# A change to a kernel

A Trainium2 kernel in raw Bass. Each change is traced through the code before it is run; then its result is given, and at the end why.

## The inputs

From the reference program:

~~~python
kernel_name = 'mk_gps_d1_gnn_r8_3ffd64'
~~~

The reference program's inputs, by name, type and shape:

~~~text
x: float32 [6250, 256]
src: int32 [106250]
dst: int32 [106250]
edge_weight: float32 [106250]
L0_gnn_weight: float32 [256, 256]
L0_mix_Wqkv: float32 [1536, 256]
L0_mix_Wout: float32 [256, 512]
L0_mix_bout: float32 [256]
L0_ffn_gate_w: float32 [256, 16]
L0_ffn_gate_b: float32 [16]
L0_ffn_w1: float32 [16, 256, 512]
L0_ffn_b1: float32 [16, 512]
L0_ffn_w2: float32 [16, 512, 256]
L0_ffn_b2: float32 [16, 256]
L0_ffn_gamma: float32 [256]
L0_ffn_beta: float32 [256]
~~~

## The kernel

This version passes the check below. Parts that the changes do not touch are left out, as marked.

~~~python
from contextlib import ExitStack
import concourse.bass as bass
from concourse import mybir
F32 = mybir.dt.float32
I32 = mybir.dt.int32
U32 = mybir.dt.uint32
ALU = mybir.AluOpType
ACT = mybir.ActivationFunctionType
AX = mybir.AxisListType
P = 128
N = 6250
D = 256
KD = D // P
CH = 7
NC = 7
NT = NC * CH
NP = NT * P
PADDED = NP - N
HEADS, DH = 8, 64
# ... lines 20 to 23 left out
GT = 3
WIN = 4
W = P // WIN
BT = GT * WIN
TILES = -(-EDGES // P)
NB = -(-TILES // BT)
NG = NB * WIN
ET = NB * BT
# ... lines 32 to 34 left out
E, F = 16, 512
FC = F // P
TS = 128
W1ROW = KD * F + FC
W2ROW = FC * D
W2BROW = W2ROW + D
PT = (0, 14, 26, 35, 42, NT)
NPART = len(PT) - 1
MOST = max(b - a for a, b in zip(PT, PT[1:]))
ROWS_OF = [min(N, PT[p + 1] * P) - PT[p] * P for p in range(NPART)]
NPOS = [(2 * n + E * (TS - 1)) // TS for n in ROWS_OF]
SURE = [-(-2 * n // TS) for n in ROWS_OF]
POS0 = [sum(NPOS[:p]) for p in range(NPART + 1)]
NPOSITIONS = POS0[NPART]
PART = [max(p for p in range(NPART) if PT[p] <= q) for q in range(NT)]
XROWS = [max(NPOS[i::2]) * TS + 2 * P for i in range(2)]
# ... lines 51 to 59 stand in the diff
def complete(q):
# ... lines 61 to 130 stand in the diff
MIXES = [w[1] for w in ORDER if w[0] == "mix"]
GATES = [w[1] for w in ORDER if w[0] == "gate"]
FINS = [w[1] for w in ORDER if w[0] == "fin1"]
MIX_AT = {q: n for n, q in enumerate(q for g in MIXES for q in range(*GROUPS[g]))}
GATE_AT = {q: n for n, q in enumerate(q for g in GATES for q in range(*GROUPS[g]))}
_AT = {w[:2]: n for n, w in enumerate(ORDER)}
GATES_BEFORE = [sum(b - a for o, (a, b) in enumerate(GROUPS) if _AT["gate", o] < _AT["mix", g]) for g in range(len(GROUPS))]
MIXES_BEFORE = [sum(b - a for o, (a, b) in enumerate(GROUPS) if _AT["mix", o] < _AT["gate", g]) for g in range(len(GROUPS))]
FIN_AT = {q: n for n, q in enumerate(q for f in FINS for q in range(*FIN[f]))}
assert MIXES == GATES == list(range(len(GROUPS)))
assert [w[1:] for w in ORDER if w[0] == "moe"] == [(p, j) for p in range(NPART) for j in range(NPOS[p])]
assert sorted(FIN_AT) == list(range(NT)) and FINS == [w[1] for w in ORDER if w[0] == "fin2"]
assert [w[1] for s in POOL_AFTER for w in s if w[0] == "pick"] == FINS
assert [w[1] for s in POOL_AFTER for w in s if w[0] == "scatter"] == list(range(NPART))
TURNS = [("kv", q) for q in range(NT)]
for _w in ORDER:
    if _w[0] in ("mix", "gate"):
        TURNS += [(_w[0], q) for q in range(*GROUPS[_w[1]])]
    if _w[0] == "rank":
# ... lines 150 to 161 stand in the diff
    return sum(g % XB == s for g in range(POS0[p + 1]))
def gps_layer(nc, x, src, dst, first_dst, edge_w, gnn_w, wkv, wq, wout, bout, gate_w, gate_b,
              w1b, w2b, gamma, beta, out):
    table = nc.dram_tensor("normed_rows", (NP, D), F32, kind="Internal").ap()
    xs = [nc.dram_tensor(f"rows_by_slot{i}", (XROWS[i], D), F32, kind="Internal").ap() for i in range(2)]
    ys = [nc.dram_tensor(f"results_by_slot{i}", (NPOS[i] * TS + (2 * P if i == NPART - 1 else 0), D), F32, kind="Internal").ap() for i in range(NPART)]
    with ExitStack() as ctx:
        def sb(name, shape, dt=F32):
            return ctx.enter_context(nc.sbuf_tensor(name, shape, dt))
        def sem(name):
            return ctx.enter_context(nc.semaphore(name))
        def sems(name, n):
            return [sem(f"{name}{i}") for i in range(n)]
        X2 = sb("X2", [P, NT, D])
        aggT = sb("aggT", [P, KD, NP])
        ring = sb("ring", [P, 2 * BT, D])
        S = [sb(f"S{i}", [P, BT, W]) for i in range(2)]
# ... lines 179 to 181 left out
        gnn_sb = sb("gnn_sb", [P, KD, D])
        M = sb("M", [P, KD, D])
        KV_ROOM = KD * 2 * INNER + 2 * NJ * D + NJ * P + 3 * 2 * INNER
        MOE_ROOM = WB * (W1ROW + W2BROW) + 2 * (FC * TS + KD * TS) + XB * D
        room = sb("room", [P, max(KV_ROOM, MOE_ROOM)])
        def carve(space):
            at = [0]
            def take(*shape):
                n = 1
                for k in shape:
                    n *= k
                at[0] += n
                assert at[0] <= space.shape[1]
                piece = space[:, at[0] - n:at[0]]
                return piece if len(shape) == 1 else piece.rearrange("p (a b) -> p a b", a=shape[0])
            return take
        take = carve(room[:, :])
        wkv_sb = take(KD, 2 * INNER)
        wq_sb = take(NJ, D)
        wout_sb = take(NJ, D)
        bd = take(NJ, P)
        sq = take(2 * INNER)
        T1 = sq.rearrange("p (a b) -> p a b", a=NJ)
        ks = [take(INNER) for _ in range(2)]
        vs = [take(INNER) for _ in range(2)]
        take = carve(room[:, :])
        w1_sb = [take(W1ROW) for _ in range(WB)]
        w2_sb = [take(W2BROW) for _ in range(WB)]
        hT = [take(FC, TS) for _ in range(2)]
# ... lines 211 to 227 stand in the diff
        upper = sb("upper", [P, P])
        gate_sb = sb("gate_sb", [P, KD, 96])
        bout_b = sb("bout_b", [P, D])
        gamma_b = sb("gamma_b", [P, D])
        beta_b = sb("beta_b", [P, D])
        gb_b = sb("gb_b", [P, E])
        logits = sb("logits", [P, MG, E])
        top8 = sb("top8", [P, MG, 8])
        top8_i = sb("top8_i", [P, MG, 8], U32)
        top = sb("top", [P, 2, NT])
        bn = sb("bn", [P, CH, 6])
        mv = sb("mv", [P, NT, 2])
        rstd = sb("rstd", [P, NT])
        nmr = sb("nmr", [P, NT])
        f_bn = sb("f_bn", [P, FG, 6])
        f_mv = sb("f_mv", [P, FG, 2])
        f_r = sb("f_r", [P, FG])
# ... lines 245 to 248 left out
        slot_f = sb("slot_f", [P, 2, NT])
        prob = sb("prob", [P, 2, NT])
        slot_i = sb("slot_i", [P, 2, NT], I32)
        etab = sb("etab", [1, NPOSITIONS], I32)
        taken = sb("taken", [1, NPOSITIONS], I32)
        fresh = sb("fresh", [1, NPOSITIONS], I32)
        small = sb("small", [P, 144])
# ... lines 256 to 265 stand in the diff
        base_b = flat[:, 2 * NG + NB:2 * NG + 2 * NB]
        ahead_w = flat[:, 2 * NG + 2 * NB:3 * NG + 2 * NB]
        gen_room = ring[:, GT:, :].rearrange("p a d -> p (a d)")
        iota_gen = gen_room[:, 0:GW]
# ... lines 270 to 274 left out
        rps = [ps[:, 2, i * E * MOST:(i + 1) * E * MOST] for i in range(2)]
# ... lines 276 to 280 left out
        xgps = ps[:, 6, 0:KD * TS]
# ... lines 282 to 287 left out
        x_in = sems("x_in", NC + 1)
# ... lines 289 to 298 left out
        gen_gathered = sems("gen_gathered", GT)
# ... lines 300 to 303 left out
        gathered = sems("gathered", 2)
# ... lines 305 to 320 left out
        k_scaled = sem("k_scaled")
        dots_done = sem("dots_done")
        bd_done = sem("bd_done")
        t1_done = sem("t1_done")
        t1_copied = sem("t1_copied")
        m_done = sem("m_done")
        m_copied = sem("m_copied")
        x_again = sems("x_again", MG)
        x_biased = sem("x_biased")
        mixed = sem("mixed")
        x2_done = sem("x2_done")
        y_bn = sem("y_bn")
        y_stats = sem("y_stats")
        y_std = sem("y_std")
        y_recip = sem("y_recip")
        y_rstd = sem("y_rstd")
        y_normed = sem("y_normed")
        gated = sem("gated")
        logit_done = sem("logit_done")
        exp_in = sem("exp_in")
        exp_done = sem("exp_done")
# ... lines 342 to 348 stand in the diff
        w1_in = sems("w1_in", WB)
        w2_in = sems("w2_in", WB)
        l1_done = sem("l1_done")
        relu_done = sem("relu_done")
# ... lines 353 to 360 stand in the diff
        f_stats = sem("f_stats")
        f_std = sem("f_std")
# ... lines 363 to 369 stand in the diff
        def after_turn_used(eng, n):
            m = n - 2
            while m >= 0 and TURNS[m][0] == "rank":
                m -= 2
            if m >= 0:
                kind, q = TURNS[m]
                if kind == "kv":
                    eng.wait_ge(kv_done, q + 1)
                elif kind == "mix":
                    eng.wait_ge(mixed, MIX_AT[q] + 1)
                else:
                    eng.wait_ge(gated, GATE_AT[q] + 1)
        def where_taken(eng, p, j, work, done):
            g = POS0[p] + j
            if j < SURE[p]:
                work()
                return
            some = eng.value_load(taken[0:1, g:g + 1], min_val=0, max_val=1)
            with eng.If(some > 0):
                work()
# ... lines 390 to 392 left out
        def run(stages, slot):
            for stage in SLOTS[slot]:
                if stage[0] in stages:
                    stages[stage[0]](*stage[1:])
# ... lines 397 to 405 left out
        def _(sp):
            sp.dma_start(X2[:, 0:2, :], rows_of(x, 0, 2)).then_inc(x_in[0], 16)
            sp.dma_start(X2[:, 2:CH, :], rows_of(x, 2, CH - 2)).then_inc(x_in[NC], 16)
            for o, i in TABLES:
                sp.dma_start(o, i).then_inc(tables_in, 16)
            for c in range(1, NC):
                sp.dma_start(X2[:, c * CH:(c + 1) * CH, :], rows_of(x, c * CH, CH)).then_inc(x_in[c], 16)
            for o, i in CONSTS:
                sp.dma_start(o, i).then_inc(consts_in, 16)
            for c in range(NC):
                sp.wait_ge(normed, ACT_ROWS * (c + 1))
                sp.wait_ge(dve_normed, c + 1)
                sp.dma_start(rows_of(table, c * CH, CH), X2[:, c * CH:(c + 1) * CH, :]).then_inc(table_out, 16)
            for o, i in LATER:
                sp.dma_start(o, i).then_inc(later_in, 16)
            sp.wait_ge(table_out, 16 * NC)
            sp.wait_ge(flag_ready, 1)
            bad = sp.value_load(flag[0:1, 0:1], min_val=0, max_val=P)
            with sp.If(bad > 0):
                with sp.Fori(0, NG) as g:
                    sp.wait_ge(gen_done, g * NW + 1)
                    sp.dma_start(idx_gen[:, :], src[:, bass.ds(g * GT, GT)]).then_inc(gen_idx_in, 16)
            def load_rows(p, j):
                if j < NPOS[p]:
                    g = POS0[p] + j
                    after(sp, xg_turned, g - XB + 1)
                    sp.dma_start(xg[g % XB], xs[p % 2][j * TS:(j + 1) * TS, :]).then_inc(xg_in[g % XB], 16)
            def load_weights(p, j):
                if j >= NPOS[p]:
                    return
                g, s = POS0[p] + j, (POS0[p] + j) % WB
                def load():
                    e = sp.value_load(etab[0:1, g:g + 1], min_val=0, max_val=E - 1)
                    after(sp, relu_done, g - WB + 1)
                    sp.dma_start(w1_sb[s], w1b[bass.ds(e, 1)].rearrange("a p w -> (a p) w")).then_inc(w1_in[s], 16)
                    after(sp, y_done, g - WB + 1)
                    sp.dma_start(w2_sb[s], w2b[bass.ds(e, 1)].rearrange("a p w -> (a p) w")).then_inc(w2_in[s], 16)
# ... lines 443 to 445 left out
                new = sp.value_load(fresh[0:1, g:g + 1], min_val=0, max_val=1)
                with sp.If(new > 0):
                    load()
                with sp.Else():
                    sp.wait_ge(w1_in[s], 16 * (g // WB))
                    sp.sem_inc(w1_in[s], 16)
                    sp.wait_ge(w2_in[s], 16 * (g // WB))
                    sp.sem_inc(w2_in[s], 16)
            def moe(p, j):
# ... lines 455 to 462 stand in the diff
                    load_rows(p, 2)
                load_rows(p, j + 3)
                load_weights(p, j + 2)
            def store(f):
# ... lines 467 to 475 stand in the diff
            pool.memset(ones[:], 1.0).then_inc(pool_consts, 1)
            pool.memset(eps_t[:], EPS).then_inc(pool_consts, 1)
            pool.memset(aggT[:, :, :], 0.0).then_inc(pool_consts, 1)
            pool.memset(bd, 0.0).then_inc(pool_consts, 1)
            pool.memset(zeros, 0.0).then_inc(pool_consts, 1)
# ... lines 481 to 489 left out
            ends = [b for b in range(1, NB) if begun(b) != begun(b - 1)] + [NB]
# ... lines 491 to 496 left out
            with pool.If(bad > 0):
                with pool.Fori(0, NG) as g:
                    pool.wait_ge(gen_idx_in, 16 * (g + 1))
                    pool.sem_inc(pool_past)
                    for t in range(GT):
                        pool.indirect_dma_start(
                            out=ring[:, t, :], out_offset=None, in_=table,
                            in_offset=bass.IndirectOffsetOnAxis(ap=idx_gen[:, t:t + 1], axis=0),
                        ).then_inc(gen_gathered[t], 16)
                pool.wait_ge(gen_done, NG * NW + 1)
            def scatter(p):
                pool.wait_ge(slots_done, p + 1)
                pool.wait_ge(y_normed, GATE_AT[PT[p + 1] - 1] + 1)
                if p == 0:
                    pool.wait_ge(zero_out, 16 * 3)
# ... lines 512 to 529 stand in the diff
                        pool.indirect_dma_start(
                            out=pk[i][k][:, n, :], out_offset=None, in_=ys[p],
                            in_offset=bass.IndirectOffsetOnAxis(ap=slot_i[:, k, q:q + 1], axis=0),
                        ).then_inc(picked[i], 16)
            pool.wait_ge(consts_in, 16 * len(CONSTS))
            for b in range(NB):
                after(pool, batch_done, b - 1)
                for m in range(min(BT, TILES - b * BT)):
                    pool.indirect_dma_start(
                        out=ring[:, b % 2 * BT + m, :], out_offset=None, in_=table,
                        in_offset=bass.IndirectOffsetOnAxis(ap=src_sb[:, b * BT + m:b * BT + m + 1], axis=0),
                    ).then_inc(gathered[b % 2], 16)
                for stage in POOL_AFTER[b]:
                    {"scatter": scatter, "pick": pick}[stage[0]](stage[1])
            for stage in POOL_AFTER[NB]:
                {"scatter": scatter, "pick": pick}[stage[0]](stage[1])
        @block.scalar
        def _(act):
            act.wait_ge(pool_consts, 2)
            for c in range(NC):
                act.wait_ge(stats_done, c + 1)
                act.activation(rstd[:, c * CH:(c + 1) * CH], mv[:, c * CH:(c + 1) * CH, 1], ACT.Sqrt,
                               bias=eps_t[:]).then_inc(std_done, 1)
                act.wait_ge(rstd_done, c + 1)
                for q in range(c * CH, c * CH + ACT_ROWS):
                    act.activation(X2[:, q, :], X2[:, q, :], ACT.Identity, bias=nmr[:, q:q + 1],
                                   scale=rstd[:, q:q + 1]).then_inc(normed, 1)
# ... lines 557 to 562 left out
            def zero_rows(t, rows):
                act.dma_start(t.rearrange("(p a) d -> p a d", p=P),
                              zeros.unsqueeze(1).to_broadcast([P, rows // P, D])).then_inc(zero_out, 16)
            def root(q):
                act.wait_ge(kv_var_done, q + 1)
                act.activation(kv_var[q % 2][:, :], kv_var[q % 2][:, :], ACT.Sqrt, bias=eps_t[:],
                               scale=1.0 / DH).then_inc(kv_std_done, 1)
            def kv(q):
                if q == 0:
                    copy_turned("kv", 0)
                if q + 1 < NT:
                    copy_turned("kv", q + 1)
# ... lines 575 to 577 left out
                after(act, kv_var_done, q)
                act.activation(sq, wide[q % 2], ACT.Square).then_inc(kv_squared, 1)
                after(act, dots_done, q - 1)
# ... lines 581 to 583 left out
                if q == 10:
                    zero_rows(ys[NPART - 1][DUMMY:, :], 2 * P)
            def mid(_):
                root(NT - 1)
                act.wait_ge(t1_done, 1)
                act.copy(T1, wide[0].rearrange("p (j d) -> p j d", j=NJ)).then_inc(t1_copied, 1)
                act.wait_ge(m_done, 1)
                act.copy(M[:, :, :], wide[1][:, 0:KD * D].rearrange("p (k d) -> p k d", k=KD)).then_inc(m_copied, 1)
            def mix(g):
                for i, q in enumerate(range(*GROUPS[g])):
                    copy_turned("mix", q)
                    act.dma_start(X2[:, q, :], x[q * P:(q + 1) * P, :]).then_inc(x_again[i], 16)
            def gate(g):
                a, b = GROUPS[g]
                act.wait_ge(y_stats, g + 1)
# ... lines 599 to 607 stand in the diff
                    if q + 1 < b:
                        row(q + 1)
                    copy_turned("gate", q)
            def rank(p):
                nt = PT[p + 1] - PT[p]
                act.wait_ge(exp_in, p + 1)
                p1 = prob[:, 1, PT[p]:PT[p + 1]]
                act.activation(p1, p1, ACT.Exp).then_inc(exp_done, 1)
                act.wait_ge(turned, TURN_AT["rank", p] + 1)
                act.copy(before_me[:, 0:E * nt], rps[0][:, 0:E * nt])
                act.copy(tot[:, 0:E * nt], rps[1][:, 0:E * nt]).then_inc(turn_copied, 1)
            def xg_copy(g):
                act.wait_ge(xg_turned, g + 1)
                after(act, l1_done, g - 1)
                act.copy(xgT[g % 2], xgps.rearrange("p (k t) -> p k t", k=KD)).then_inc(xg_copied, 1)
# ... lines 623 to 626 left out
            def moe(p, j):
# ... lines 628 to 631 left out
                if j + 1 < NPOS[p]:
                    xg_copy(g + 1)
                def relu():
                    act.wait_ge(l1_done, g + 1)
                    after(act, l2_done, g - 1)
                    for f in range(FC):
                        r = act.activation(hT[s][:, f, :], hps[:, f * TS:(f + 1) * TS], ACT.Relu,
                                           bias=w1_sb[g % WB][:, KD * F + f:KD * F + f + 1])
                    r.then_inc(relu_done, 1)
                where_taken(act, p, j, relu, relu_done)
                if j:
# ... lines 643 to 654 stand in the diff
                act.activation(f_r[:, 0:n], f_mv[:, 0:n, 1], ACT.Sqrt, bias=eps_t[:]).then_inc(f_std, 1)
            for b in range(NB + 1):
                if b < NB:
# ... lines 658 to 665 stand in the diff
                for j in range(CH):
                    if j == 0:
                        dve.wait_ge(x_in[c], 16)
                    if c == 0 and j == 2:
                        dve.wait_ge(x_in[NC], 16)
                    dve.bn_stats(bn[:, j, :], X2[:, c * CH + j, :])
# ... lines 672 to 675 left out
            def scale_chunk(c):
                cols = slice(c * CH, (c + 1) * CH)
                dve.wait_ge(std_done, c + 1)
                dve.reciprocal(rstd[:, cols], rstd[:, cols])
                dve.drain()
                dve.scalar_tensor_tensor(out=nmr[:, cols], in0=mv[:, cols, 0], scalar=-1.0, in1=rstd[:, cols],
                                         op0=ALU.mult, op1=ALU.mult)
                dve.drain().then_inc(rstd_done, 1)
                for q in range(c * CH + ACT_ROWS, (c + 1) * CH):
                    ins = dve.tensor_scalar(X2[:, q, :], X2[:, q, :], rstd[:, q:q + 1], nmr[:, q:q + 1],
                                            ALU.mult, ALU.add)
# ... lines 687 to 760 left out
            def select(b):
                cols = slice(b * BT, (b + 1) * BT)
                after(dve, batch_done, b - 1)
                dve.tensor_tensor(S[b % 2][:, :, :], iota[:, 0:W].unsqueeze(1).to_broadcast([P, BT, W]),
                                  dstrel[:, cols].unsqueeze(2).to_broadcast([P, BT, W]), ALU.is_equal).then_inc(compared, 1)
# ... lines 766 to 768 left out
                dve.tensor_tensor(S[b % 2][:, :, :], S[b % 2][:, :, :],
                                  ew[:, cols].unsqueeze(2).to_broadcast([P, BT, W]), ALU.mult).then_inc(selected, 1)
            def add(b):
                start = dve.value_load(base_i[0:1, b:b + 1], min_val=0, max_val=NP - P)
                dve.wait_ge(placed_done, b + 1)
                after(dve, agg_added, b)
                win = aggT[:, :, bass.ds(start, P)]
                dve.tensor_tensor(win, win, placed[b % 2].rearrange("p (k n) -> p k n", k=KD), ALU.add).then_inc(agg_added, 1)
            def scale_k(q):
# ... lines 778 to 780 left out
                dve.tensor_tensor(kv_s[:, :], kv_r[:, 0:HEADS], kv_r[:, HEADS:], ALU.mult).then_inc(kv_s_done, 1)
                dve.wait_ge(kv_s_done, q + 1)
                after(dve, dots_done, q - 1)
                dve.tensor_tensor(ks[q % 2].rearrange("p (h d) -> p h d", d=DH),
                                  wide[q % 2][:, 0:INNER].rearrange("p (h d) -> p h d", d=DH),
                                  kv_s[:, :].unsqueeze(2).to_broadcast([P, HEADS, DH]), ALU.mult).then_inc(k_scaled, 1)
            def kv(q):
# ... lines 788 to 790 left out
                dve.tensor_reduce(kv_var[q % 2][:, :], sq.rearrange("p (h d) -> p h d", d=DH), AX.X,
                                  ALU.add).then_inc(kv_var_done, 1)
            def mid(_):
                scale_k(NT - 1)
                dve.wait_ge(dots_done, NT)
                for a in range(2):
                    half = slice(a * DH, (a + 1) * DH)
                    dve.tensor_scalar(bd[half, :, half], dotps[half, :, half], 1.0 / N, None, ALU.mult).then_inc(bd_done, 1)
                dve.wait_ge(later_in, 16 * len(LATER))
            def mix(g):
                a, b = GROUPS[g]
                def biased(q):
                    i = q - a
                    dve.wait_ge(x_again[i], 16 * sum(GROUPS[o][1] - GROUPS[o][0] > i for o in range(g + 1)))
                    dve.tensor_tensor(X2[:, q, :], X2[:, q, :], bout_b[:, :], ALU.add).then_inc(x_biased, 1)
# ... lines 806 to 811 stand in the diff
                        biased(q + 1)
                    dve.wait_ge(mixed, MIX_AT[q] + 1)
                    dve.wait_ge(x_biased, MIX_AT[q] + 1)
                    dve.tensor_tensor(X2[:, q, :], X2[:, q, :], lps[MIX_AT[q] % 2], ALU.add).then_inc(x2_done, 1)
                    if q > a:
                        stats(q - 1)
                stats(b - 1)
                dve.wait_ge(y_bn, MIX_AT[b - 1] + 1)
# ... lines 820 to 825 stand in the diff
                dve.reciprocal(rstd[:, a:b], rstd[:, a:b]).then_inc(y_recip, 1)
                dve.wait_ge(y_recip, g + 1)
                dve.scalar_tensor_tensor(out=nmr[:, a:b], in0=mv[:, a:b, 0], scalar=-1.0, in1=rstd[:, a:b],
                                         op0=ALU.mult, op1=ALU.mult).then_inc(y_rstd, 1)
                for q in range(a, b):
                    dve.wait_ge(gated, GATE_AT[q] + 1)
                    dve.tensor_tensor(logits[:, q - a, :], gps[GATE_AT[q] % 2][:, 0:E], gb_b[:, :], ALU.add).then_inc(logit_done, 1)
                dve.drain()
                for i in range(b - a):
                    dve.max(out=top8[:, i, :], in_=logits[:, i, :])
                dve.drain()
                for i in range(b - a):
                    dve.max_index(out=top8_i[:, i, :], in_max=top8[:, i, :], in_values=logits[:, i, :])
                dve.drain()
                dve.tensor_copy(top[:, :, a:b], top8[:, 0:b - a, 0:2].rearrange("p j k -> p k j"))
                dve.tensor_copy(slot_f[:, :, a:b], top8_i[:, 0:b - a, 0:2].rearrange("p j k -> p k j"))
                dve.drain()
            def views(p):
                nt = PT[p + 1] - PT[p]
                return nt, slice(PT[p], PT[p + 1]), [t[:, 0:E * nt] for t in (H1, H2, Hs, before_me, scan, tot)]
            def rank(p):
                nt, cols, (h1, h2, hs, _, _, _) = views(p)
                dve.tensor_tensor(prob[:, 1, cols], top[:, 1, cols], top[:, 0, cols], ALU.subtract).then_inc(exp_in, 1)
                for k, h in enumerate((h1, h2)):
                    dve.tensor_tensor(h.rearrange("p (e i) -> p e i", e=E), iota[:, 0:E].unsqueeze(2).to_broadcast([P, E, nt]),
# ... lines 851 to 861 left out
                dve.tensor_tensor(hs, h1, h2, ALU.add).then_inc(hot_done, 1)
            def slots(p):
# ... lines 864 to 866 left out
                dve.wait_ge(turn_copied, TURN_AT["rank", p] + 1)
# ... lines 868 to 897 left out
                same = Hs[0:1, 64:64 + npos - WB]
# ... lines 899 to 914 left out
                if p == NPART - 1:
# ... lines 916 to 921 left out
                    for k in range(2):
                        dve.tensor_tensor(small[:, 134 + k:135 + k], small[:, 132 + k:133 + k], pad, ALU.mult)
                    dve.drain()
                    for k in range(2):
                        dve.tensor_tensor(slot_f[:, k, NT - 1:NT], slot_f[:, k, NT - 1:NT], small[:, 134 + k:135 + k], ALU.add)
# ... lines 927 to 929 left out
                dve.tensor_scalar(prob[:, 0, cols], prob[:, 1, cols], 1.0, None, ALU.add)
                dve.drain().then_inc(slots_done, 1)
                dve.reciprocal(prob[:, 0, cols], prob[:, 0, cols])
                dve.drain()
                dve.tensor_tensor(prob[:, 1, cols], prob[:, 1, cols], prob[:, 0, cols], ALU.mult)
            def moe_y(p, j):
# ... lines 936 to 938 left out
                after(dve, ys_out[s], 16 * (g // 2))
                dve.tensor_tensor(yo[s], ops, w2_sb[g % WB][:, W2ROW:], ALU.add).then_inc(y_done, 1)
            def moe(p, j):
                if j:
                    moe_y(p, j - 1)
                if j + 1 == NPOS[p]:
                    moe_y(p, j)
# ... lines 946 to 961 stand in the diff
                for n in range(b - a):
                    dve.wait_ge(f_bn_done, n0 + n + 1)
                    agg = dve.bn_aggr(f_mv[:, n, :], f_bn[:, n, :])
                agg.then_inc(f_stats, 1)
            def fin2(f):
                a, b = FIN[f]
# ... lines 968 to 984 stand in the diff
                if b + 1 < NB:
                    select(b + 1)
                if b:
                    add(b - 1)
                run({"kv": kv, "mid": mid, "mix": mix, "gate": gate, "rank": rank, "slots": slots, "moe": moe,
                     "fin1": fin1, "fin2": fin2}, b)
        @block.tensor
        def _(pe):
            def edges(b):
                pe.wait_ge(selected, b + 1)
                pe.wait_ge(gathered[b % 2], 16 * sum(min(BT, TILES - o * BT) for o in range(b % 2, b + 1, 2)))
                after(pe, agg_added, b - 1)
                for t in range(GT):
                    for w in range(WIN):
                        m = w * GT + t
                        mm = pe.matmul(acc[b % 2][w * W:(w + 1) * W, :], S[b % 2][:, m, :], ring[:, b % 2 * BT + m, :],
# ... lines 1001 to 1003 left out
            def place(b):
                pe.wait_ge(acc_copied, b + 1)
                pe.wait_ge(pm_ready, b + 1)
                for k in range(KD):
# ... lines 1008 to 1010 left out
            def turn(kind, q, rows):
                n = TURN_AT[kind, q]
                after(pe, turn_copied, n)
                for k in range(KD):
                    mm = pe.transpose(tps[:, k * P:(k + 1) * P], rows[:, k * P:(k + 1) * P], ident[:])
                mm.then_inc(turned, 1)
# ... lines 1017 to 1033 left out
            def kv(q):
# ... lines 1035 to 1041 left out
            def mid(_):
# ... lines 1043 to 1050 left out
                for k in range(KD):
# ... lines 1052 to 1056 left out
            def mix(g):
                a, b = GROUPS[g]
                turn("mix", a, X2[:, a, :])
                for q in range(a, b):
                    if q + 1 < b:
                        turn("mix", q + 1, X2[:, q + 1, :])
                    n, t = MIX_AT[q], TURN_AT["mix", q]
                    pe.wait_ge(turn_copied, t + 1)
                    pe.wait_ge(agg_added, complete(q))
                    after(pe, x2_done, n - 1)
                    after(pe, logit_done, GATES_BEFORE[g])
                    for k in range(KD):
                        pe.matmul(lps[n % 2], tT[t % 2][:, k * P:(k + 1) * P], M[:, k, :], start=(k == 0), stop=False)
                    for k in range(KD):
                        mm = pe.matmul(lps[n % 2], aggT[:, k, q * P:(q + 1) * P], gnn_sb[:, k, :], start=False, stop=(k == KD - 1))
                    mm.then_inc(mixed, 1)
            def gate(g):
# ... lines 1074 to 1080 stand in the diff
                        turn_y(q + 1)
                    n, t = GATE_AT[q], TURN_AT["gate", q]
                    pe.wait_ge(turn_copied, t + 1)
                    after(pe, logit_done, n - 1)
                    after(pe, x2_done, MIXES_BEFORE[g])
                    for k in range(KD):
                        mm = pe.matmul(gps[n % 2], tT[t % 2][:, k * P:(k + 1) * P], gate_sb[:, k, :],
                                       start=(k == 0), stop=(k == KD - 1))
                    mm.then_inc(gated, 1)
            def rank(p):
                nt = PT[p + 1] - PT[p]
                pe.wait_ge(hot_done, p + 1)
                after(pe, turn_copied, TURN_AT["rank", p])
                for k, by in enumerate((upper, ones)):
                    mm = pe.matmul(rps[k][:, 0:E * nt], by[:, :], Hs[:, 0:E * nt], start=True, stop=True, skip_group_check=True)
                mm.then_inc(turned, 1)
            def xg_turn(g):
                pe.wait_ge(xg_in[g % XB], 16 * (g // XB + 1))
                after(pe, xg_copied, g)
                for k in range(KD):
# ... lines 1101 to 1124 left out
            def moe(p, j):
# ... lines 1126 to 1207 left out
~~~

## The check

Each version is built for the chip and then run in the instruction-level simulator with its race detector on. The run must end, and the outputs must be finite and agree with the reference within bounds. A version can fail by a data race, a semaphore race, a deadlock, NaN or inf, wrong values, a read of memory that it has not written, or a refusal by the build. The simulator fills memory that was never written with NaN and refuses most reads of bytes that still belong to an earlier tile.

## Change 1, to the kernel above

~~~diff
--- before.py
+++ after.py
@@ -51,9 +51,10 @@
 DUMMY = NPOS[-1] * TS
 WB = 3
 XB = 4
-MG = 5
+MG = 2
 GROUPS = [(a + i, min(a + i + MG, b)) for a, b in zip(PT, PT[1:]) for i in range(0, b - a, MG)]
 FG = 4
+FB = 3
 FIN = [(a + i, min(a + i + FG, b)) for a, b in zip(PT, PT[1:]) for i in range(0, b - a, FG)]
 FIN_OF = [[f for f in range(len(FIN)) if PART[FIN[f][0]] == p] for p in range(NPART)]
 SLACK = 6
@@ -61,70 +62,84 @@
     return min(NB, -(-(EDGES * P * (q + 1) + N * P * SLACK) // (N * P * BT)))
 def begun(b):
     return sum(complete(q) <= b for q in range(NT))
-KV_SLOTS = 20
-ROOM = 12.8
-EXPERT = 4.5
+GATHER, EDGES_PE, KV_PE, MID_PE, MIX_PE, GATE_PE, TAKEN_PE, LEFT_PE = 1.254, 2.1, 5.0, 11.0, 2.1, 1.0, 3.75, 1.5
+LAG = 3.0
 def plan():
     slots = [[] for _ in range(NB + 1)]
     pool = [[] for _ in range(NB + 1)]
-    for q in range(NT):
-        slots[q * KV_SLOTS // NT].append(("kv", q))
-    slots[KV_SLOTS - 1].append(("mid", 0))
-    mixed, gated, ready = 0, 0, {}
-    tiles = []
-    def gate(work, g, b):
-        work.append(("gate", g))
-        if GROUPS[g][1] in PT:
-            p = PART[GROUPS[g][0]]
-            work += [("rank", p), ("slots", p)]
-            ready[p] = b + 4
-            pool[min(b + 2, NB)].append(("scatter", p))
-            tiles.extend((p, j) for j in range(NPOS[p]))
-    for b in range(KV_SLOTS, NB):
-        room = ROOM
-        work = slots[b]
-        while gated < mixed:
-            gate(work, gated, b)
-            room -= 0.66 * (GROUPS[gated][1] - GROUPS[gated][0])
-            gated += 1
-        while mixed < len(GROUPS) and complete(GROUPS[mixed][1] - 1) <= b and room > 0:
-            work.append(("mix", mixed))
-            room -= 1.95 * (GROUPS[mixed][1] - GROUPS[mixed][0])
-            mixed += 1
-        while tiles and ready[tiles[0][0]] <= b and room > 0:
-            p, j = tiles.pop(0)
-            work.append(("moe", p, j))
-            room -= EXPERT if j < SURE[p] + 8 else 1.5
+    kvs = list(range(NT))
+    mixes, gates, routes = list(range(len(GROUPS))), [], []
+    tiles, ready = [], {}
+    landed, now = 0.0, 0.0
+    todo, begun_fins = list(range(len(FIN))), []
+    def emit(work, b, part_ready):
+        if routes:
+            what, p = routes.pop(0)
+            work.append((what, p))
+            if what == "slots":
+                ready[p] = b + 4
+                pool[min(b + 3, NB)].append(("scatter", p))
+                tiles.extend((p, j) for j in range(NPOS[p]))
+            return 0.5
+        if len(gates) > 1 or gates and not (mixes and complete(GROUPS[mixes[0]][1] - 1) <= b):
+            g = gates.pop(0)
+            work.append(("gate", g))
+            if GROUPS[g][1] in PT:
+                p = PART[GROUPS[g][0]]
+                routes.extend([("rank", p), ("slots", p)])
+            return GATE_PE * (GROUPS[g][1] - GROUPS[g][0])
+        if mixes and complete(GROUPS[mixes[0]][1] - 1) <= b:
+            g = mixes.pop(0)
+            gates.append(g)
+            work.append(("mix", g))
+            return MIX_PE * (GROUPS[g][1] - GROUPS[g][0])
+        return 0.0
+    def expert(work, b):
+        if not tiles or ready[tiles[0][0]] > b:
+            return 0.0
+        p, j = tiles.pop(0)
+        work.append(("moe", p, j))
+        return TAKEN_PE if j < SURE[p] + 9 else LEFT_PE
+    for b in range(NB):
+        landed += GATHER * BT
+        now = max(now, landed) + EDGES_PE
+        until = landed + GATHER * (BT + sum(2 * (PT[w[1] + 1] - PT[w[1]]) for w in pool[b])) + LAG
+        while now < until:
+            before = now
+            if kvs:
+                slots[b].append(("kv", kvs.pop(0)))
+                now += KV_PE
+                if not kvs:
+                    slots[b + 1].append(("mid", 0))
+                continue
+            if ("mid", 0) in slots[b + 1]:
+                break
+            if slots[b] == [("mid", 0)]:
+                now += MID_PE
+            now += emit(slots[b], b, ready)
+            now += expert(slots[b], b)
+            if now == before:
+                break
+        landed += GATHER * sum(2 * (PT[w[1] + 1] - PT[w[1]]) for w in pool[b])
     tail = slots[NB]
-    def experts(n):
-        for _ in range(n):
-            if tiles and ready[tiles[0][0]] < NB:
-                tail.append(("moe",) + tiles.pop(0))
-    def fin(f):
-        tail.append(("fin1", f))
-        tail.append(("fin2", f))
-    while mixed < len(GROUPS) or gated < len(GROUPS):
-        while gated < mixed:
-            gate(tail, gated, NB)
-            gated += 1
-            experts(2)
-        if mixed < len(GROUPS):
-            tail.append(("mix", mixed))
-            mixed += 1
-            experts(2)
-    todo = list(range(len(FIN)))
+    while mixes or gates or routes:
+        emit(tail, NB - 1 if False else NB, ready)
+        if len(tiles) and ready[tiles[0][0]] < NB + 3:
+            expert(tail, NB + 3)
+    def next_fin():
+        if begun_fins:
+            tail.append(("fin2", begun_fins.pop()))
+        if todo and (PART[FIN[todo[0]][0]] < (tiles[0][0] if tiles else NPART)):
+            begun_fins.append(todo[0])
+            tail.append(("fin1", todo.pop(0)))
     while tiles:
+        next_fin()
         for _ in range(3):
-            if tiles:
-                tail.append(("moe",) + tiles.pop(0))
-        if todo and PART[FIN[todo[0]][0]] < (tiles[0][0] if tiles else NPART - 1):
-            fin(todo.pop(0))
-    for f in todo:
-        fin(f)
-    fins = [w[1] for w in tail if w[0] == "fin1"]
-    picks = [("pick", f) for f in fins]
-    at = [w[0] for w in pool[NB]].index("scatter") if pool[NB] else 0
-    pool[NB] = picks[:2] + pool[NB] + picks[2:]
+            expert(tail, NB + 4)
+    while todo or begun_fins:
+        next_fin()
+    picks = [("pick", w[1]) for w in tail if w[0] == "fin1"]
+    pool[NB] = [w for w in pool[NB] if w[1] < NPART - 1] + picks[:2] + [("scatter", NPART - 1)] + picks[2:]
     return slots, pool
 SLOTS, POOL_AFTER = plan()
 ORDER = [w for s in SLOTS for w in s]
@@ -150,12 +165,9 @@
         TURNS.append(("rank", _w[1]))
 TURN_AT = {t: n for n, t in enumerate(TURNS)}
 def fin_buffer(f):
-    return FINS.index(f) % 2
+    return FINS.index(f) % FB
 def fin_before(f):
-    same = [g for g in FINS[:FINS.index(f)] if fin_buffer(g) == fin_buffer(f)]
-    return sum(FIN[g][1] - FIN[g][0] for g in same), (same[-1] if same else None)
-def sent_before(p, i):
-    return sum(PT[o + 1] - PT[o] > i for o in range(p))
+    return sum(FIN[g][1] - FIN[g][0] for g in FINS[:FINS.index(f)] if fin_buffer(g) == fin_buffer(f))
 def positions_with(s, p):
     return sum(g % 2 == s for g in range(POS0[p + 1]))
 def rows_loaded(s, p):
@@ -211,17 +223,16 @@
         xg = [take(D) for _ in range(XB)]
         xgT = [take(KD, TS) for _ in range(2)]
         R = E * MOST
-        take = carve(aggT[:, 0, 0:PT[1] * P])
+        desk = sb("desk", [P, 6 * R + 2 * D + max(NPOS) * E])
+        take = carve(desk[:, :])
         H1, H2, Hs, before_me, scan, tot = [take(R) for _ in range(6)]
-        take = carve(aggT[:, 1, 0:PT[1] * P])
+        cmp_t = take(max(NPOS), E)
         yo = [take(D) for _ in range(2)]
-        cmp_t = take(max(NPOS), E)
         dstrel = sb("dstrel", [P, ET])
         ew = sb("ew", [P, ET])
         src_sb = sb("src_sb", [P, ET], I32)
         relp = sb("relp", [P, NB])
         base_i = sb("base_i", [P, NB], I32)
-        tile_in = sb("tile_in", [P, MOST, D])
         ident = sb("ident", [P, P])
         iota = sb("iota", [P, P])
         ones = sb("ones", [P, P])
@@ -256,10 +267,11 @@
         flag = sb("flag", [1, 1], I32)
         idx_gen = sb("idx_gen", [P, GT], I32)
         dst_gen = sb("dst_gen", [P, GT])
-        pk = [[ring[:, BT * i + k * FG:BT * i + (k + 1) * FG, :] for k in range(2)] for i in range(2)]
-        zt = [ring[:, BT * i + 2 * FG:BT * (i + 1), :] for i in range(2)]
-        zeros = tile_in[:, 0, :]
-        flat = tile_in[:, 1:, :].rearrange("p a d -> p (a d)")
+        last_add = [aggT[:, :, q * P:(q + 1) * P] for q in range(NT)]
+        pk = [[ring[:, (2 * i + k) * FG:(2 * i + k + 1) * FG, :] for k in range(2)] for i in range(FB)]
+        zt = [pk[i][0] for i in range(FB)]
+        zeros = desk[:, 0:D]
+        flat = desk[:, D:]
         first_i = flat[:, 0:NG].bitcast(I32)
         base_w = flat[:, NG:2 * NG]
         lowest = flat[:, 2 * NG:2 * NG + NB]
@@ -342,7 +354,8 @@
         hot_done = sem("hot_done")
         slots_done = sem("slots_done")
         zero_out = sem("zero_out")
-        scattered = sems("scattered", MOST)
+        scattered = sem("scattered")
+        w_done = sem("w_done")
         xg_in = sems("xg_in", XB)
         xg_turned = sem("xg_turned")
         xg_copied = sem("xg_copied")
@@ -353,8 +366,7 @@
         l2_done = sem("l2_done")
         y_done = sem("y_done")
         ys_out = sems("ys_out", 2)
-        picked = sems("picked", 2)
-        z_row = sem("z_row")
+        picked = sems("picked", FB)
         f_half = sem("f_half")
         f_summed = sem("f_summed")
         f_bn_done = sem("f_bn_done")
@@ -363,7 +375,7 @@
         f_recip = sem("f_recip")
         f_scaled = sem("f_scaled")
         f_done = sem("f_done")
-        f_out = sems("f_out", 2)
+        f_out = sems("f_out", FB)
         def after(eng, s, n):
             if n > 0:
                 eng.wait_ge(s, n)
@@ -455,8 +467,7 @@
                 if j == 0:
                     sp.wait_ge(slots_done, p + 1)
                     load_weights(p, 0)
-                    for i in range(PT[p + 1] - PT[p]):
-                        sp.wait_ge(scattered[i], 32 * (sent_before(p, i) + 1))
+                    sp.wait_ge(scattered, 32 * PT[p + 1])
                     load_rows(p, 0)
                     load_rows(p, 1)
                     load_weights(p, 1)
@@ -467,9 +478,15 @@
                 for i, q in enumerate(range(*FIN[f])):
                     sp.wait_ge(f_done, FIN_AT[q] + 1)
                     sp.dma_start(out[q * P:(q + 1) * P, :], zt[fin_buffer(f)][:, i, :]).then_inc(f_out[fin_buffer(f)], 16)
+            late = []
+            def fin2(f):
+                for o in late:
+                    store(o)
+                late[:] = [f]
             for b in range(NB + 1):
-                run({"moe": moe, "fin2": store}, b)
-            for i in range(2):
+                run({"moe": moe, "fin2": fin2}, b)
+            store(late[0])
+            for i in range(FB):
                 sp.wait_ge(f_out[i], 16 * sum(FIN[f][1] - FIN[f][0] for f in FINS if fin_buffer(f) == i))
         @block.gpsimd
         def _(pool):
@@ -512,18 +529,16 @@
                 if p >= 2:
                     for s in range(XB):
                         pool.wait_ge(xg_in[s], 16 * rows_loaded(s, p - 2))
-                for i, q in enumerate(range(PT[p], PT[p + 1])):
+                for q in range(PT[p], PT[p + 1]):
                     for k in range(2):
                         pool.indirect_dma_start(
                             out=xs[p % 2], out_offset=bass.IndirectOffsetOnAxis(ap=slot_i[:, k, q:q + 1], axis=0),
-                            in_=tile_in[:, i, :], in_offset=None).then_inc(scattered[i], 16)
+                            in_=X2[:, q, :], in_offset=None).then_inc(scattered, 16)
             def pick(f):
                 p, i = PART[FIN[f][0]], fin_buffer(f)
                 for s in range(2):
                     pool.wait_ge(ys_out[s], 16 * positions_with(s, p))
-                prior = fin_before(f)[1]
-                if prior is not None:
-                    pool.wait_ge(f_summed, FIN_AT[FIN[prior][1] - 1] + 1)
+                after(pool, f_out[i], 16 * fin_before(f))
                 pool.wait_ge(batch_done, NB)
                 for n, q in enumerate(range(*FIN[f])):
                     for k in range(2):
@@ -599,9 +614,8 @@
                 act.activation(rstd[:, a:b], mv[:, a:b, 1], ACT.Sqrt, bias=eps_t[:]).then_inc(y_std, 1)
                 act.wait_ge(y_rstd, g + 1)
                 def row(q):
-                    i = q - PT[PART[q]]
-                    after(act, scattered[i], 32 * sent_before(PART[q], i))
-                    act.activation(tile_in[:, i, :], X2[:, q, :], ACT.Identity, bias=nmr[:, q:q + 1],
+                    act.wait_ge(w_done, GATE_AT[q] + 1)
+                    act.activation(X2[:, q, :], X2[:, q, :], ACT.Identity, bias=nmr[:, q:q + 1],
                                    scale=rstd[:, q:q + 1]).then_inc(y_normed, 1)
                 row(a)
                 for q in range(a, b):
@@ -643,12 +657,6 @@
                     store_y(p, j - 1)
                 if j + 1 == NPOS[p]:
                     store_y(p, j)
-            def fin1(f):
-                i = fin_buffer(f)
-                after(act, f_out[i], 16 * fin_before(f)[0])
-                for n, q in enumerate(range(*FIN[f])):
-                    act.activation(zt[i][:, n, :], X2[:, q, :], ACT.Identity, bias=nmr[:, q:q + 1],
-                                   scale=rstd[:, q:q + 1]).then_inc(z_row, 1)
             def fin2(f):
                 n = FIN[f][1] - FIN[f][0]
                 act.wait_ge(f_stats, FINS.index(f) + 1)
@@ -658,8 +666,7 @@
                     act.wait_ge(batch_done, b + 1)
                     after(act, placed_done, b - 1)
                     act.copy(accs[b % 2][:, :], acc[b % 2]).then_inc(acc_copied, 1)
-                run({"kv": kv, "mid": mid, "mix": mix, "gate": gate, "rank": rank, "moe": moe, "fin1": fin1,
-                     "fin2": fin2}, b)
+                run({"kv": kv, "mid": mid, "mix": mix, "gate": gate, "rank": rank, "moe": moe, "fin2": fin2}, b)
         @block.vector
         def _(dve):
             def stats_chunk(c):
@@ -806,6 +813,9 @@
                 def stats(q):
                     dve.wait_ge(x2_done, MIX_AT[q] + 1)
                     dve.bn_stats(bn[:, q - a, :], X2[:, q, :]).then_inc(y_bn, 1)
+                def last(q):
+                    dve.tensor_tensor(last_add[q], X2[:, q, :].rearrange("p (k n) -> p k n", k=KD),
+                                      beta_b[:, :].rearrange("p (k n) -> p k n", k=KD), ALU.add).then_inc(w_done, 1)
                 biased(a)
                 for q in range(a, b):
                     if q + 1 < b:
@@ -820,6 +830,8 @@
                 for q in range(a, b):
                     agg = dve.bn_aggr(mv[:, q, :], bn[:, q - a, :])
                 agg.then_inc(y_stats, 1)
+                for q in range(a, b):
+                    last(q)
             def gate(g):
                 a, b = GROUPS[g]
                 dve.wait_ge(y_std, g + 1)
@@ -946,16 +958,16 @@
             def fin1(f):
                 a, b = FIN[f]
                 i, n0 = fin_buffer(f), FIN_AT[a]
-                dve.wait_ge(picked[i], 32 * (fin_before(f)[0] + b - a))
-                for k in range(2):
-                    for n in range(b - a):
-                        q, z = a + n, zt[i][:, n, :]
-                        if k == 0:
-                            dve.wait_ge(z_row, n0 + n + 1)
-                        else:
-                            dve.wait_ge(f_half, n0 + n + 1)
-                        dve.scalar_tensor_tensor(out=z, in0=pk[i][k][:, n, :], scalar=prob[:, k, q:q + 1], in1=z,
-                                                 op0=ALU.mult, op1=ALU.add).then_inc((f_half, f_summed)[k], 1)
+                dve.wait_ge(picked[i], 32 * (fin_before(f) + b - a))
+                for n in range(b - a):
+                    q, z = a + n, zt[i][:, n, :]
+                    dve.scalar_tensor_tensor(out=z, in0=z, scalar=prob[:, 0, q:q + 1], in1=X2[:, q, :],
+                                             op0=ALU.mult, op1=ALU.add).then_inc(f_half, 1)
+                for n in range(b - a):
+                    q, z = a + n, zt[i][:, n, :]
+                    dve.wait_ge(f_half, n0 + n + 1)
+                    dve.scalar_tensor_tensor(out=z, in0=pk[i][1][:, n, :], scalar=prob[:, 1, q:q + 1], in1=z,
+                                             op0=ALU.mult, op1=ALU.add).then_inc(f_summed, 1)
                 for n in range(b - a):
                     dve.wait_ge(f_summed, n0 + n + 1)
                     dve.bn_stats(f_bn[:, n, :], zt[i][:, n, :]).then_inc(f_bn_done, 1)
@@ -968,17 +980,17 @@
                 i, n0 = fin_buffer(f), FIN_AT[a]
                 dve.wait_ge(f_stats, FINS.index(f) + 1)
                 for n in range(b - a):
-                    q, z = a + n, zt[i][:, n, :]
+                    z = zt[i][:, n, :]
                     dve.scalar_tensor_tensor(out=z, in0=z, scalar=f_mv[:, n, 0:1], in1=gamma_b[:, :],
-                                             op0=ALU.subtract, op1=ALU.mult)
-                    dve.tensor_tensor(X2[:, q, :], X2[:, q, :], beta_b[:, :], ALU.add).then_inc(f_scaled, 1)
+                                             op0=ALU.subtract, op1=ALU.mult).then_inc(f_scaled, 1)
                 dve.wait_ge(f_std, FINS.index(f) + 1)
                 dve.reciprocal(f_r[:, 0:b - a], f_r[:, 0:b - a]).then_inc(f_recip, 1)
                 dve.wait_ge(f_recip, FINS.index(f) + 1)
                 for n in range(b - a):
-                    q, z = a + n, zt[i][:, n, :]
+                    q = a + n
+                    z = zt[i][:, n, :].rearrange("p (k n) -> p k n", k=KD)
                     dve.wait_ge(f_scaled, n0 + n + 1)
-                    dve.scalar_tensor_tensor(out=z, in0=z, scalar=f_r[:, n:n + 1], in1=X2[:, q, :],
+                    dve.scalar_tensor_tensor(out=z, in0=z, scalar=f_r[:, n:n + 1], in1=last_add[q],
                                              op0=ALU.mult, op1=ALU.add).then_inc(f_done, 1)
             select(0)
             for b in range(NB + 1):
@@ -1074,7 +1086,7 @@
                 a, b = GROUPS[g]
                 def turn_y(q):
                     pe.wait_ge(y_normed, GATE_AT[q] + 1)
-                    turn("gate", q, tile_in[:, q - PT[PART[q]], :])
+                    turn("gate", q, X2[:, q, :])
                 turn_y(a)
                 for q in range(a, b):
                     if q + 1 < b:
~~~

### Trace

1. The hunks in order.
- `MG` 5→2: `GROUPS`, `x_again` (now 2 semaphores), `logits`, `top8`. New `FB = 3`.
- `plan()` rewritten: order of mix, gate, rank, slots, moe, fin1, fin2, scatter, pick.
- `fin_buffer` modulo 3; `fin_before` returns a count; `sent_before` removed.
- New `desk` holds H1…tot, `cmp_t`, `yo`; `tile_in` removed.
- `last_add[q]` in `aggT`; `pk` over `ring`, `zt[i] = pk[i][0]`; `zeros`, `flat` alias `desk`.
- `scattered` becomes one semaphore; `w_done` added; `z_row` removed; three `picked`, three `f_out`.
- SP waits `scattered >= 32 * PT[p + 1]`; stores run one fin late.
- Pool scatters from `X2`; `pick` waits `f_out`.
- ACT `row` normalises `X2` in place after `w_done`; ACT `fin1` removed.
- DVE `last(q)`; `fin1` and `fin2` rewritten.
- PE gate turn reads `X2`.

2. Space and shapes. R = 16·14 = 224; `NPOS[0]` = (3584 + 2032)//128 = 43. `desk` = 1344 + 512 + 688 = 2544 columns, 10176 B, against 14336 B of `tile_in`: SBUF shrinks and the carve takes exactly 2544. `flat` drops from 3328 to 2288 columns; its printed users reach 3·NG + 2·NB = 14·NB, and `EDGES` is left out. `pk` ends at row (2·2 + 1 + 1)·4 = 24 = 2·BT, inside `ring`. The new operands of `last`, `row`, `fin1` and `fin2` are fp32 SBUF on DVE or ACT.

3. The start of the plan. The 49 kv stages cost 5.0 each against about 15 per slot (1.254·12), so they fill somewhat under 20 slots, then `mid`. First `emit`: `gates` empty, mix 0 is issued, `gates = [0]`. Second `emit`: `len(gates) > 1` is false, and group 1 = (2, 4) needs `complete(3) <= b`; `complete(3)` is about NB·512/6250 + 1, below the slot reached unless NB exceeds roughly 200. So mix 1 follows, and `expert` adds nothing since `tiles` is empty. The order is mix 0, mix 1, gate 0, mix 2, gate 1.

4. `x_again` under `MG = 2`. ACT: `copy_turned("mix", q)` then `act.dma_start(X2[:, q, :], …).then_inc(x_again[i], 16)`. Tiles 0 and 2 both increment `x_again[0]`. DVE `biased(0)` waits `x_again[0] >= 16`, `biased(2)` waits 32. Is the load of tile 2 issued only after DVE has passed the wait for 16?
- ACT reaches it after `copy_turned("mix", 2)`. Its body is left out (557 to 562); the printed helper `after_turn_used` gives `mixed >= MIX_AT[0] + 1 = 1`, and the copy needs PE's turn of tile 2.
- PE turns tile 2 at the head of `mix(1)`, behind the matmuls of q = 0 and 1. Their wait is `after(pe, x2_done, n - 1)` with n = 0 and 1: counts −1 and 0, so no wait is emitted. `logit_done` is waited at `GATES_BEFORE[0] = 0`, also none. `agg_added >= complete(q)` comes from DVE adds that precede `run`.
- If a slot boundary falls between the two mixes: ACT waits `batch_done >= b + 2`, PE `edges(b + 1)` waits `selected >= b + 2` and `agg_added >= b`. DVE issues `select(b + 1)` and `add(b - 1)` before `run(…, b)`, so these carry nothing of `biased(0)`.
No printed chain leads from DVE's wait to the second load. The Trainium skill, "DMA: Bandwidth & Descriptors", states that HWDGE completion is not FIFO per issuing engine and that two transfers in flight on one semaphore can fill each other's count. The wait for 16 can therefore be met by increments of tile 2's load.

5. Why the earlier constant covered this: with `MG = 5`, the turn of tile 5 follows the matmul of q = 4, which waits `x2_done >= 3`, and DVE has passed `biased(0)` before that. Later in the new plan a gate lies between mixes: ACT `gate(0)` waits `y_rstd >= 1`, which DVE raises after its `mix(1)`, so the load of tile 4 follows the wait for 32. The gap is the pair mix 0, mix 1, and any later pair after `gates` has drained, if nothing between the two makes ACT or PE wait for later DVE work.

6. `last_add`. `last(q)` writes `aggT` columns of tile q after DVE's `wait_ge(mixed, MIX_AT[q] + 1)`, so PE has read them, and PE had waited `agg_added >= complete(q)`. It reads `X2[q]` after `x2_done` was waited in `stats(q)`. Do later `add` windows reach back into tile q? They start at `base_i`, which depends on data and on lines left out; `SLACK = 6` tiles of edges is the margin, and the clamp NP − P is tile 48, complete only at NB. The read in `fin2` follows `w_done` → `y_normed` → `gated`, waited on DVE.

7. In-place `row(q)`. `act.wait_ge(w_done, GATE_AT[q] + 1)` orders it after `last(q)`; `MIX_AT` equals `GATE_AT` by the assert on `MIXES == GATES`. `y_stats` covers `bn_stats`. Readers: PE waits `y_normed`, scatter waits `y_normed`, DVE `fin1` sits behind `gated`. Nothing writes `X2[q]` afterwards, so dropping ACT's `scattered` wait frees no overwrite.

8. Values. Before: (z − mean)·gamma·r + (X2 + beta), with X2 un-normalised. Now `last_add` holds that sum, taken before normalising, in the same (k n) split on both sides. `fin1` gives pk0·p0 + normed + pk1·p1, the former sum.

9. `zeros` and `flat` in `desk`. H1 is first written in DVE `rank(0)`, which follows `gated` for tile 13 and hence every ACT `row` of part 0, the writes that used to overwrite `tile_in`. What orders the `zero_rows` reads before those rows is not followed here; the new writer is later in the same chain.

10. One `scattered`. SP waits 448, 832, 1120, 1344, 1568. `scatter(p + 1)` waits `slots_done`, `y_normed` and `xg_in` of part p − 1, not SP's wait for part p. It is ordered only where DVE runs a `moe_y` of part p before `slots(p + 1)`. For p = 3 with an expert backlog in the tail, `scatter(4)` may increment while the wait for 1344 is open. This depends on NB and stays a possible second fault of the same kind, met later.

11. Fin pipeline. `next_fin` appends fin2(f) before fin1(f + 1), so `f_bn`, `f_mv`, `f_r` keep one user; DVE waits `f_stats` and `f_std` in between. Writing f for the place in `FINS`: pick f + 3 waits `f_out` of f, which follows `f_done`, hence the `picked` wait of f. SP stores f at its fin2(f + 1) stage, ahead of fin1(f + 3) in the order. `picks[:2]` have `fin_before = 0` and precede `scatter(4)`, which needs only `slots_done >= 5`, raised before any fin. No cycle forms.

12. Weighing. No build refusal or deadlock follows from the printed lines. The first fault met should be step 4: `x_again[0] >= 16` in `biased(0)` with the loads of tiles 0 and 2 unordered against it, a property of the program on every schedule. It may surface as a race on `X2[0]`, but its origin is the count. Step 10 comes second. The forecast is a semaphore race.

Verdict before the run: it fails with a semaphore race (chance of passing: 12 in 100).

### Result

The version failed with a semaphore race.

~~~text
SemaphoreRace: Activation (I-10839) increments semaphore 155:x_again0 from 16 to 32 and is not ordered after DVE (I-15743)'s wait for it >= 16, which can be met by Activation (I-10831) (incremented it to 16) and also by this update: on hardware the wait may pass after either.
~~~

## Trying a fix

Step 4: Activation I-10831 and I-10839 are the loads of tiles 0 and 2 on `x_again0`; DVE I-15743 is the wait for 16 in `biased(0)`. The repair rotates four semaphores by `MIX_AT`. Step 10's likely repeat on `scattered` is split by part parity.

~~~diff
--- before.py
+++ after.py
@@ -338,5 +338,5 @@
         m_done = sem("m_done")
         m_copied = sem("m_copied")
-        x_again = sems("x_again", MG)
+        x_again = sems("x_again", 4)
         x_biased = sem("x_biased")
         mixed = sem("mixed")
@@ -355,5 +355,5 @@
         slots_done = sem("slots_done")
         zero_out = sem("zero_out")
-        scattered = sem("scattered")
+        scattered = sems("scattered", 2)
         w_done = sem("w_done")
         xg_in = sems("xg_in", XB)
@@ -468,5 +468,5 @@
                     sp.wait_ge(slots_done, p + 1)
                     load_weights(p, 0)
-                    sp.wait_ge(scattered, 32 * PT[p + 1])
+                    sp.wait_ge(scattered[p % 2], 32 * sum(PT[o + 1] - PT[o] for o in range(p % 2, p + 1, 2)))
                     load_rows(p, 0)
                     load_rows(p, 1)
@@ -534,5 +534,5 @@
                         pool.indirect_dma_start(
                             out=xs[p % 2], out_offset=bass.IndirectOffsetOnAxis(ap=slot_i[:, k, q:q + 1], axis=0),
-                            in_=X2[:, q, :], in_offset=None).then_inc(scattered, 16)
+                            in_=X2[:, q, :], in_offset=None).then_inc(scattered[p % 2], 16)
             def pick(f):
                 p, i = PART[FIN[f][0]], fin_buffer(f)
@@ -606,7 +606,7 @@
                 act.copy(M[:, :, :], wide[1][:, 0:KD * D].rearrange("p (k d) -> p k d", k=KD)).then_inc(m_copied, 1)
             def mix(g):
-                for i, q in enumerate(range(*GROUPS[g])):
+                for q in range(*GROUPS[g]):
                     copy_turned("mix", q)
-                    act.dma_start(X2[:, q, :], x[q * P:(q + 1) * P, :]).then_inc(x_again[i], 16)
+                    act.dma_start(X2[:, q, :], x[q * P:(q + 1) * P, :]).then_inc(x_again[MIX_AT[q] % 4], 16)
             def gate(g):
                 a, b = GROUPS[g]
@@ -808,6 +808,5 @@
                 a, b = GROUPS[g]
                 def biased(q):
-                    i = q - a
-                    dve.wait_ge(x_again[i], 16 * sum(GROUPS[o][1] - GROUPS[o][0] > i for o in range(g + 1)))
+                    dve.wait_ge(x_again[MIX_AT[q] % 4], 16 * (MIX_AT[q] // 4 + 1))
                     dve.tensor_tensor(X2[:, q, :], X2[:, q, :], bout_b[:, :], ALU.add).then_inc(x_biased, 1)
                 def stats(q):
~~~

The load of mix n follows PE's turn n, behind matmul n - 2, which waits `x2_done >= n - 3`; DVE has then passed the wait of mix n - 4. `scatter(p + 2)` waits for `xg_in` of part p, whose loads follow SP's `scattered` wait. Three semaphores are added, fewer than the change freed. The rewritten plan and the data-dependent `aggT` windows may still hide another fault. Chance of passing: 66 in 100.

The patched version passed the check.

The run confirms that rotating `x_again` by `MIX_AT` closes the reported race; the path through `copy_turned` rests on left-out lines. The patch cures that fault: it adds no wait, keeps the new order of stages, and costs three semaphores. The split of `scattered` was not tested alone, so the pass does not show that it was needed. The patched version was not run on a chip.

## Why change 1 failed

The message reports a missing order. An increment that a wait does not count is safe when it is ordered after the wait, or after the increments that the wait counted. For tile 2's load neither held: nothing orders it after DVE's wait, and separate DMAs on one queue do not complete in order.

With `MG = 5` the next use was tile 5, behind the matmul of q = 4, which waits `x2_done >= 3`.

A chip is exposed too: the Trainium skill, "DMA: Bandwidth & Descriptors", states that two DMAs in flight on one semaphore can fill each other's count, so `biased(0)` could read a partly landed `X2[:, 0, :]` (not run).

The trace in hindsight. Step 4 decided it. Step 11 is false in one clause: `scatter(4)` does not need only `slots_done >= 5`; it also waits `y_normed >= 49` and `xg_in` for the rows loaded up to part 2, as step 10 lists in general form. Its conclusion, no cycle, held in the passing run. The "only" in step 10 is also too strong: ACT's `moe(p, 0)` calls `xg_copy(g + 1)`, which waits `xg_turned` and so, through PE's wait on `xg_in`, follows SP's `scattered` wait. An ACT `moe(p, 0)` ahead of `rank(p + 1)` therefore gives the order too, since `slots(p + 1)` waits for the `turn_copied` of that rank. Step 3's order mix 0, mix 1 rested on an unprinted NB; the message fits it. Steps 2, 4 and 6 leaned on left-out lines (`EDGES`, `copy_turned`, `base_i`), and step 9 did not follow the `zero_rows` ordering. The patched version leaves the places of steps 2, 6 and 9 as they were, and they drew no objection in the simulator. The patched version splits `scattered` by part parity, so its pass does not tell whether the single semaphore of step 10 raced under this plan.

To carry over. When a group size that also sets the number of DMA semaphores shrinks, or the stage order changes, find the next DMA on each semaphore and follow the waits back to confirm that it is ordered after the consumer's wait for the previous count, or after the increments which that wait counts. Test the first trips, where `after(…, n - 1)` emits no wait.
